# A change to a kernel

A Trainium2 kernel in raw Bass. Each change is traced through the code before it is run; then its result is given, and at the end why.

## The inputs

From the reference program:

~~~python
kernel_name = 'mk_adj_resnorm_d4_adj_r2_0249e4'
~~~

The reference program's inputs, by name, type and shape:

~~~text
x: float32 [8, 1024, 128]
adj: float32 [1024, 1024]
L0_gnn_weight: float32 [128, 128]
L0_gnn_bias: float32 [128]
L1_gnn_q: float32 [128, 128]
L1_gnn_k: float32 [128, 128]
L1_gnn_v: float32 [128, 128]
L2_gnn_g_w: float32 [257]
L2_gnn_g_b: float32 []
L2_gnn_weight: float32 [128, 128]
L2_gnn_bias: float32 [128]
L3_gnn_weight: float32 [3, 1, 128, 128]
L3_gnn_bias: float32 [1, 1, 128]
~~~

## The kernel

This version passes the check below. Parts that the changes do not touch are left out, as marked.

~~~python
import concourse.bass as bass
from concourse import mybir
from contextlib import ExitStack
import numpy as np
F32 = mybir.dt.float32
F16 = mybir.dt.float16
U32 = mybir.dt.uint32
ALU = mybir.AluOpType
ACT = mybir.ActivationFunctionType
AX = mybir.AxisListType
B, N, D = 8, 1024, 128
P = 128
C = N // P
HALF = 512
EPS = 1e-5
NORM_FLOOR = 1e-12
MIN_MAX = 1e-30
POW2_MASK = 0x7F800000
X_UP = 16.0
SUM_UP = 4096.0
SJ_UP = 1024.0
W_DOWN = 1.0 / 32
Q_DOWN = 1.0 / 4
ADJ_UP = 256.0
LAP_UP = 64.0
LO_UP = 2048.0
P_UP = 16.0
Y0_DOWN = 1.0 / 1024
Y2_DOWN = 1.0 / 1024
TANH_CAP = 8.0
ROOT, ARG, SHIFT = 5, 6, 7
LN_ARG = 5
LN_LINKS = 6
END = 4
L2_LINKS = 4
WEIGHTS_AT = 3
V_CHUNKS = 4
AVW = 130
RING = 4
AHEAD = 3
class Count:
    def __init__(self, eng, sem, b, per):
        self.eng, self.sem, self.base, self.per, self.n = eng, sem, b * per, per, 0
    def mark(self, ins):
        ins.then_inc(self.sem, 1)
        self.n += 1
    def wait(self):
        self.eng.wait_ge(self.sem, self.base + self.n)
    def link(self, ins):
        self.mark(ins)
        self.wait()
    def end(self):
        assert self.n == self.per, (self.n, self.per)
class Stage:
    def __init__(self, x3, xq, gr, pq, u, outb, acc):
        self.x3, self.xq, self.gr, self.pq, self.u, self.outb, self.acc = x3, xq, gr, pq, u, outb, acc
def adj_resnorm(nc, x, adj, w0, b0, q, k, v, gw, gb, w2, b2, w3, b3, out):
    ctx = ExitStack()
    with ctx:
        def sb(name, shape, dt=F32):
            return ctx.enter_context(nc.sbuf_tensor(name, shape, dt))
        def ps(name, shape):
            return ctx.enter_context(nc.psum_tensor(name, shape, F32))
        def sem(name):
            return ctx.enter_context(nc.semaphore(name))
# ... lines 66 to 81 left out
        c_w0, c_tanh, c_v, c_l2, c_u, c_o = (coef[:, j:j + 1] for j in range(6))
# ... lines 83 to 89 left out
        gr = sb("gr", [P, 2, N], F16)
# ... lines 91 to 95 left out
        x2 = sb("x2", [P, C, D])
# ... lines 97 to 107 left out
        xq = sb("xq", [P, 2, N], F16)
        pq = sb("pq", [P, C, D])
        u = sb("u", [P, C, D])
        outb = sb("outb", [P, C, D])
# ... lines 112 to 114 left out
        small = sb("small", [P, 5, 8, C])
# ... lines 116 to 120 left out
        r0 = ps("r0", [P, N])
        r1 = ps("r1", [P, N])
        av = ps("av", [P, 3, HALF])
        m7 = ps("m7", [P, HALF])
        r2 = av[:].rearrange("p a n -> p (a n)")[:, 0:N]
        def cd(ap):
            return ap.rearrange("p (c d) -> p c d", c=C)
        z_all = Stage(x3, xq, gr, pq, u, outb, r0)
        z_end = Stage(cd(att[:, 0]), x1T, p_hi[:, 0:2], cd(att[:, 1]), cd(att[:, 2]), cd(att[:, 3]), r1)
# ... lines 130 to 137 left out
        S = {n_: sem(n_) for n_ in names}
        adj_in = [sem(f"adj_in{c}") for c in range(C)]
        block = ctx.enter_context(nc.Block())
        def half(h):
            return slice(h * HALF, (h + 1) * HALF)
        def chunk(c):
            return slice(c * P, (c + 1) * P)
        def half_chunks(h):
            return slice(h * C // 2, (h + 1) * C // 2)
        def is_first(i, n):
            return isinstance(i, int) and i == n
        def iterations(eng, body):
            body(-1, True, False, False, False)
            body(0, True, True, False, False)
            body(1, True, True, True, False)
            body(2, True, True, True, True)
            with eng.Fori(3, B - 1) as i:
                body(i, True, True, True, True)
            body(B - 1, False, True, True, True)
        x_v = x.rearrange("b (c p) d -> b p c d", p=P)
        @block.sync
        def _(sp):
            sp.dma_start(x0[:], x_v[0]).then_inc(S["x_in"], 16)
            adj_v = adj.rearrange("(c p) m -> c p m", p=P)
            for c in range(C):
                sp.dma_start(adj_rows[:, c, :], adj_v[c]).then_inc(adj_in[c], 16)
                if c == 1:
                    for dst, src in ((b0_bc[:], b0), (b2_bc[:], b2), (b3_bc[:], b3.rearrange("a b d -> (a b d)")),
                                     (wj_bc[:], gw[0:D]), (wi_bc[:], gw[D:2 * D]),
                                     (wr_gb[:, 0:1], gw[2 * D:2 * D + 1]), (wr_gb[:, 1:2], gb)):
                        sp.dma_start(dst, src.partition_broadcast(P)).then_inc(S["w_in"], 16)
            out_v = out.rearrange("b (c p) d -> b p c d", p=P)
            def body(i, nxt, cur, prev, last):
                if nxt and cur:
                    sp.wait_ge(S["e0"], i + 1)
                    sp.dma_start(x0[:], x_v[i + 1]).then_inc(S["x_in"], 16)
                if last:
                    sp.wait_ge(S["ln3_a"], i - 1)
                    sp.dma_start(out_v[i - 2], outb[:]).then_inc(S["stored"], 16)
            iterations(sp, body)
            sp.wait_ge(S["ln3_a"], B - 1)
            sp.dma_start(out_v[B - 2], outb[:]).then_inc(S["stored"], 16)
            for h in range(2):
                sp.wait_ge(S["ln3_v"], h + 1)
                sp.wait_ge(S["ln3_a"], B + h)
                sp.dma_start(out_v[B - 1][:, half_chunks(h)], z_end.outb[:, half_chunks(h)]).then_inc(S["stored"], 16)
            sp.wait_ge(S["stored"], 16 * (B + 1))
        @block.gpsimd
        def _(pool):
            nc.gpsimd.memset(ident[:], 0.0).then_inc(S["ident_ok"], 1)
            pool.wait_ge(S["ident_ok"], 1)
            nc.gpsimd.affine_select(out=ident[:], in_=ident[:], compare_op=ALU.not_equal, fill=1.0, base=0,
                                    pattern=[[-1, P]], channel_multiplier=1).then_inc(S["ident_ok"], 1)
            nc.gpsimd.memset(minus_half[:], -0.5).then_inc(S["ident_ok"], 1)
            pool.wait_ge(S["ident_ok"], 3)
            def inverse_root(dst, src):
                return nc.gpsimd.tensor_tensor(dst, src, minus_half[:], ALU.pow)
            def norm_root(k_, b):
                pool.wait_ge(S[f"ln{k_}"], LN_LINKS * b + LN_ARG)
                inverse_root(small[:, k_, ROOT], small[:, k_, ARG]).then_inc(S[f"ln{k_}_r"], 1)
            def body(i, nxt, cur, prev, last):
                if is_first(i, B - 1):
                    return
                if prev:
                    norm_root(2, i - 1)
                if last:
                    norm_root(3, i - 2)
                if is_first(i, 0):
                    norm_root(1, i)
                if is_first(i, -1):
                    pool.wait_ge(S["deg_ok"], C)
                    inverse_root(dis[:], deg[:]).then_inc(S["dis_ok"], 1)
                if nxt:
                    pool.wait_ge(S["e0_c"], 8 * (i + 2))
                    inverse_root(small[:, 4, ROOT], small[:, 4, ARG]).then_inc(S["norm_r"], 1)
                if nxt:
                    norm_root(0, i + 1)
                if prev and cur:
                    norm_root(1, i)
            iterations(pool, body)
            norm_root(2, B - 2)
            norm_root(3, B - 3)
            norm_root(1, B - 1)
            norm_root(2, B - 1)
            norm_root(3, B - 2)
            for h in range(2):
                hc = half_chunks(h)
                pool.wait_ge(S["ln3"], LN_LINKS * (B - 1 + h) + LN_ARG)
                nc.gpsimd.tensor_tensor(small[:, END, ROOT, hc], small[:, END, ARG, hc], minus_half[:, hc],
                                        ALU.pow).then_inc(S["ln3_r"], 1)
        @block.scalar
        def _(act):
            for dst, src in ((q_sb, q), (k_sb, k)):
                act.dma_start(dst, src).then_inc(S["wq_in"], 16)
            for dst, src in ((w0_sb, w0), (v_sb, v), (w2_sb[:], w2)):
                act.dma_start(dst, src).then_inc(S["w_in"], 16)
            act.dma_start(w3_sb, w3.rearrange("k o c d -> c (k o) d")).then_inc(S["w_in"], 16)
            def copy(dst, src, scale=1.0, **more):
                return nc.scalar.activation(dst, src, ACT.Copy, scale=scale, **more)
            def x0_hi(b):
                act.wait_ge(S["x_st"], 5 * (b + 1))
                copy(x0s[:, 0], x0[:], xinv[:]).then_inc(S["x_hi"], 1)
            x0_hi(0)
            for c in range(C):
# ... lines 242 to 244 left out
                copy(adjT[:, :, chunk(c)], src, LO_UP * P_UP).then_inc(S["adj_cp"], 1)
            def degrees(first, last_):
                for c in range(first, last_):
                    copy(junk[:, c * N:(c + 1) * N], adj_rows[:, c, :], accum_out=deg[:, c:c + 1]).then_inc(S["deg_ok"], 1)
            def lap_hi_part(*rows):
                for c in rows:
                    act.wait_ge(S["lap_st"], 2 * (c + 1))
                    copy(lap[:, 0, c, :], (lap_f, lap_g)[c % 2]).then_inc(S["lap_hi"], 1)
            def norm(k_, b, t, first):
                act.wait_ge(S[f"ln{k_}"], LN_LINKS * (b + 1))
                for j in range(first, C):
                    l_ = nc.scalar.activation(t[:, j], t[:, j], ACT.Identity, scale=small[:, k_, ROOT, j:j + 1],
                                              bias=small[:, k_, SHIFT, j:j + 1])
                l_.then_inc(S[f"ln{k_}_a"], 1)
            def copy_x2(b):
                act.wait_ge(S["ln1_v"], b + 1)
                act.wait_ge(S["ln1_a"], b + 1)
                if not is_first(b, 0):
                    act.wait_ge(S["y2_mm"], 2 * b)
                copy(x2s[:, 0], x2[:], X_UP).then_inc(S["x2_hi"], 1)
            def y2_hi(b, h):
                act.wait_ge(S["y2_mm"], 2 * b + h + 1)
                copy(yT[:, 0, half(h)], m7[:], Y2_DOWN).then_inc(S["y2_hi"], 1)
            def x3t_hi(z, b, h):
                act.wait_ge(S["x3t_mm"], 2 * b + h + 1)
                copy(z.xq[:, 0, half(h)], z.acc[:, half(h)], X_UP).then_inc(S["x3t_hi"], 1)
            def r_hi(z, b, h):
                act.wait_ge(S["r_mm"], 2 * b + h + 1)
                copy(z.gr[:, 0, half(h)], r2[:, half(h)], W_DOWN).then_inc(S["r_hi"], 1)
            def p_copy(z, b):
                act.wait_ge(S["p_mm"], b + 1)
                copy(z.pq[:], cd(z.acc[:]), W_DOWN * Q_DOWN).then_inc(S["p_cp"], 1)
            def q_hi(z, b, h):
                act.wait_ge(S["q_ok"], 2 * b + h + 1)
                if h == 0:
                    act.wait_ge(S["u_mm"], b + 1)
                copy(cd(z.xq[:, 0])[:, half_chunks(h)], z.pq[:, half_chunks(h)]).then_inc(S["q_hi"], 1)
            def body(i, nxt, cur, prev, last):
                t8 = i * C
                def y2_half(h):
                    if h == 0:
                        act.wait_ge(S["p0_mm"], 2 * (i + 1))
                    y2_hi(i - 1, h)
                def y0_half(h):
                    act.wait_ge(S["y0_mm"], 2 * (i + 1) + h + 1)
                    if prev and h == 0:
                        act.wait_ge(S["p2_mm"], i)
                    copy(yT[:, 0, half(h)], r1[:, half(h)], Y0_DOWN).then_inc(S["y0_hi"], 1)
                def p_hi_part(t):
                    act.wait_ge(S["pm"], t8 + t + 1)
                    if not (is_first(i, 0) and t < RING):
                        act.wait_ge(S["av_mm"], t8 + t - RING + 1)
                    s = t % RING
                    copy(p_hi[:, s], att[:, s], 1.0 / LO_UP).then_inc(S["ph"], 1)
                if cur:
                    for t in range(C):
                        s = t % RING
                        act.wait_ge(S["s_mm"], t8 + t + 1)
                        if not (is_first(i, 0) and t < RING):
                            act.wait_ge(S["pl"], t8 + t - RING + 1)
                        nc.scalar.activation(att[:, s], (r1, r0)[t % 2][:], ACT.Tanh, scale=c_tanh).then_inc(S["th"], 1)
                        act.wait_ge(S["th"], t8 + t + 1)
                        nc.scalar.activation(att[:, s], att[:, s], ACT.Exp, scale=TANH_CAP).then_inc(S["ex"], 1)
# ... lines 308 to 338 left out
                if prev:
                    if last:
                        act.wait_ge(S["o_mm"], i - 1)
                    for h in range(2):
                        x3t_hi(z_all, i - 1, h)
# ... lines 344 to 354 left out
                if nxt:
                    norm(0, i + 1, x1, V_CHUNKS)
                    for h in range(2):
                        act.wait_ge(S["x1t_mm"], 2 * (i + 1) + h + 1)
                        copy(x1T[:, 0, half(h)], r1[:, half(h)], X_UP).then_inc(S["x1t_hi"], 1)
                if is_first(i, -1):
                    lap_hi_part(0)
# ... lines 362 to 365 left out
                if nxt:
                    for h in range(2):
                        act.wait_ge(S["g_mm"], 2 * (i + 1) + h + 1)
                        if prev and h == 0:
                            act.wait_ge(S["t_mm"], 2 * i)
                        copy(gr[:, 0, half(h)], r2[:, half(h)], W_DOWN).then_inc(S["g_hi"], 1)
                    if is_first(i, -1):
                        lap_hi_part(1)
                    for h in range(2):
                        act.wait_ge(S["v_mm"], 2 * (i + 1) + h + 1)
                        if cur and h == 0:
                            act.wait_ge(S["av_mm"], C * (i + 1))
                        copy(vhi[:, half_chunks(h), 0:D], cd(r1[:])[:, half_chunks(h)], W_DOWN).then_inc(S["v_hi"], 1)
                    act.wait_ge(S["v_hi"], 2 * (i + 2))
                    copy(vhs[:, :, 0:D], vhi[:, :, 0:D], 1.0 / LO_UP).then_inc(S["v_s"], 1)
                if prev and cur:
                    copy_x2(i)
            iterations(act, body)
            y2_hi(B - 2, 1)
            norm(2, B - 2, x3, V_CHUNKS)
            act.wait_ge(S["o_mm"], B - 2)
            for h in range(2):
                x3t_hi(z_all, B - 2, h)
            for h in range(2):
                r_hi(z_all, B - 2, h)
            act.wait_ge(S["q_lo"], 2 * (B - 2))
            p_copy(z_all, B - 2)
            norm(1, B - 1, x2, V_CHUNKS)
            copy_x2(B - 1)
            norm(3, B - 3, outb, 0)
            act.wait_ge(S["p2_mm"], B - 1)
            for h in range(2):
                y2_hi(B - 1, h)
            q_hi(z_all, B - 2, 0)
            norm(2, B - 1, z_end.x3, V_CHUNKS)
            for h in range(2):
                x3t_hi(z_end, B - 1, h)
            q_hi(z_all, B - 2, 1)
            for h in range(2):
                r_hi(z_end, B - 1, h)
            p_copy(z_end, B - 1)
            for h in range(2):
                q_hi(z_end, B - 1, h)
            norm(3, B - 2, outb, 0)
            for h in range(2):
                act.wait_ge(S["ln3"], LN_LINKS * (B + h))
                for j in range(h * C // 2 + 2, (h + 1) * C // 2):
                    l_ = nc.scalar.activation(z_end.outb[:, j], z_end.outb[:, j], ACT.Identity,
                                              scale=small[:, END, ROOT, j:j + 1], bias=small[:, END, SHIFT, j:j + 1])
                l_.then_inc(S["ln3_a"], 1)
        @block.vector
        def _(dve):
            tt = nc.vector.tensor_tensor
            ts = nc.vector.tensor_scalar
            stt = nc.vector.scalar_tensor_tensor
            def row(ap, n=C):
                return ap.unsqueeze(1).to_broadcast([P, n, D])
            def chunk_stats(k_, src, chunks=range(C)):
                for j in chunks:
                    l_ = nc.vector.bn_stats(stats[:, k_, j].rearrange("p a k -> p (a k)"), src[:, j])
                return l_
            def ln_stats(k_, b, src):
                chunk_stats(k_, src).then_inc(S[f"ln{k_}"], 1)
            def ln_arg(k_, b, cs=slice(0, C), at=None):
                ch = Count(dve, S[f"ln{k_}"], b, LN_ARG)
                ch.base, ch.n = LN_LINKS * b, 1
                ch.wait()
                at = k_ if at is None else at
                st, sm = stats[:, at, cs], small[:, at, :, cs]
                me, mo = st[:, :, 0, 1], st[:, :, 1, 1]
                tt(sm[:, 0], me, mo, ALU.add)
                tt(sm[:, 1], me, mo, ALU.subtract)
                ch.link(tt(sm[:, 2], st[:, :, 0, 2], st[:, :, 1, 2], ALU.add))
                tt(sm[:, 3], sm[:, 1], sm[:, 1], ALU.mult)
                ch.link(ts(sm[:, 4], sm[:, 0], -0.5, None, ALU.mult))
                ch.link(stt(sm[:, 0], sm[:, 3], D / 4.0, sm[:, 2], ALU.mult, ALU.add))
                ch.mark(ts(sm[:, ARG], sm[:, 0], 1.0 / D, EPS, ALU.mult, ALU.add))
                ch.end()
            def ln_begin(k_, b, src):
                ln_stats(k_, b, src)
                ln_arg(k_, b)
            def ln_shift(k_, b, cs=slice(0, C), at=None):
                dve.wait_ge(S[f"ln{k_}_r"], b + 1)
                sm = small[:, k_ if at is None else at, :, cs]
                tt(sm[:, SHIFT], sm[:, 4], sm[:, ROOT], ALU.mult).then_inc(S[f"ln{k_}"], 1)
            def ln_norm(k_, b, t):
                dve.wait_ge(S[f"ln{k_}"], LN_LINKS * (b + 1))
                sm = small[:, k_]
                for j in range(V_CHUNKS):
                    l_ = ts(t[:, j], t[:, j], sm[:, ROOT, j:j + 1], sm[:, SHIFT, j:j + 1], ALU.mult, ALU.add)
                l_.then_inc(S[f"ln{k_}_v"], 1)
            nc.vector.memset(ones[:], 1.0)
            nc.vector.memset(one_sj[:, :, 0:1], 1.0)
            nc.vector.memset(vhi[:, :, D:D + 1], 1.0)
            nc.vector.memset(vhs[:, :, D:D + 1], 1.0 / LO_UP).then_inc(S["const_ok"], 1)
            def x0_max(b):
                dve.wait_ge(S["x_in"], 16 * (b + 1))
                nc.vector.tensor_reduce(xmax[:], x0[:].rearrange("p c d -> p (c d)"), AX.X, ALU.max,
                                        apply_absolute_value=True).then_inc(S["x_max"], 1)
            def x0_scale_read(b):
                dve.wait_ge(S["x_sum"], b + 1)
                ts(xpow[:], m7[:, 4:5], MIN_MAX, None, ALU.max).then_inc(S["x_st"], 1)
            def x0_scales(b):
                ch = Count(dve, S["x_st"], b, 5)
                ch.n = 1
                ch.wait()
                ch.link(ts(xpow[:].bitcast(U32), xpow[:].bitcast(U32), POW2_MASK, None, ALU.bitwise_and))
                ch.link(nc.vector.reciprocal(xinv[:], xpow[:]))
                ch.mark(ts(c_y0[:], xpow[:], 1.0 / SUM_UP, None, ALU.mult))
                ch.mark(ts(xinv[:], xinv[:], SUM_UP, None, ALU.mult))
                ch.end()
            def x0_lo(b):
                dve.wait_ge(S["x_hi"], b + 1)
                stt(x0s[:, 1], x0[:], xinv[:], x0s[:, 0], ALU.mult, ALU.subtract).then_inc(S["x_lo"], 1)
            x0_max(0)
            dve.wait_ge(S["qk_t"], 1)
# ... lines 482 to 488 left out
            def weights_max():
                dve.wait_ge(S["w_in"], 16 * 11)
                tt(w3c[:, 2], w3_sb[:, 0], w3_sb[:, 2], ALU.subtract)
                nc.vector.tensor_copy(w3c[:, 0], w3_sb[:, 2])
                nc.vector.tensor_copy(w3c[:, 1], w3_sb[:, 1]).then_inc(S["m_cp"], 1)
                dve.wait_ge(S["m_cp"], 2)
                for j, w in enumerate((w0_sb, m_sb, v_sb, w2_sb[:], w3c.rearrange("p k d -> p (k d)"))):
                    nc.vector.tensor_reduce(wmax[:, j:j + 1], w, AX.X, ALU.max,
                                            apply_absolute_value=True).then_inc(S["w_max"], 1)
# ... lines 498 to 540 left out
            def lap_row(*rows):
                for c in rows:
                    f = (lap_f, lap_g)[c % 2]
                    if c >= 2:
                        dve.wait_ge(S["lap_lo"], c - 1)
                    stt(f, adjT[:, c, :], dis[:, c:c + 1], dis_bc, ALU.mult, ALU.mult).then_inc(S["lap_st"], 1)
                    dve.wait_ge(S["lap_st"], 2 * c + 1)
                    stt(f[:, chunk(c)], ident[:], LAP_UP, f[:, chunk(c)], ALU.mult, ALU.add).then_inc(S["lap_st"], 1)
            def lap_lo_part(*rows):
                for c in rows:
                    dve.wait_ge(S["lap_hi"], c + 1)
                    tt(lap[:, 1, c, :], (lap_f, lap_g)[c % 2], lap[:, 0, c, :], ALU.subtract).then_inc(S["lap_lo"], 1)
            def split_lo(dst, src, scale, hi, name, count):
                dve.wait_ge(S[name + "_hi"], count)
                stt(dst, src, scale, hi, ALU.mult, ALU.subtract).then_inc(S[name + "_lo"], 1)
            def y2_lo(b, h):
                split_lo(yT[:, 1, half(h)], m7[:], Y2_DOWN, yT[:, 0, half(h)], "y2", 2 * b + h + 1)
            def sums_read(b, src):
                dve.wait_ge(S["xx_mm"], b + 1)
                nc.vector.tensor_copy(xs[:, 0:3], src[:, 0:3]).then_inc(S["xb_c"], 1)
            def sums(b):
                ch = Count(dve, S["xb_c"], b, 2)
                ch.n = 1
                ch.wait()
                ts(xb[:, 0], xs[:, 0:1].to_broadcast([P, P]), 1.0 / X_UP, None, ALU.mult)
                ch.link(tt(xs[:, 3:4], xs[:, 1:2], xs[:, 2:3], ALU.add))
                ch.end()
                ts(xb[:, 1], xs[:, 3:4].to_broadcast([P, P]), wjp[:, 3:4], None, ALU.mult).then_inc(S["xb_ok"], 1)
            def l2_read(ch, b, src):
                dve.wait_ge(S["rr_mm"], b + 1)
                nc.vector.tensor_copy(tmp[:, 0], src[:, 0:P])
                ch.mark(tt(r2b[:], src[:, P:2 * P], b2_bc[:], ALU.add))
            def l2_rank_one(ch, z):
                ch.wait()
                for j in range(C):
                    l_ = stt(z.x3[:, j], tmp[:, 0], sig[:, j:j + 1], x2[:, j], ALU.mult, ALU.add)
                ch.mark(l_)
            def l2_row(ch, z):
                ch.wait()
                ch.link(tt(z.x3[:], z.x3[:], row(r2b[:]), ALU.add))
            def l2_end(ch, z, b):
                dve.wait_ge(S["p2_mm"], b + 1)
                ch.link(stt(z.x3[:], cd(z.acc[:]), c_l2, z.x3[:], ALU.mult, ALU.add))
                ch.end()
            def x3t_lo(z, b, h):
                split_lo(z.xq[:, 1, half(h)], z.acc[:, half(h)], X_UP, z.xq[:, 0, half(h)], "x3t", 2 * b + h + 1)
            def r_lo(z, b, h):
                split_lo(z.gr[:, 1, half(h)], r2[:, half(h)], W_DOWN, z.gr[:, 0, half(h)], "r", 2 * b + h + 1)
            def u_part(z, b):
                dve.wait_ge(S["u_mm"], b + 1)
                stt(z.u[:], cd(r2), c_u, row(b3_bc[:]), ALU.mult, ALU.add).then_inc(S["u_ok"], 1)
            def q_part(z, b, h):
                hc = half_chunks(h)
                dve.wait_ge(S["t_mm"], 2 * b + h + 1)
                dve.wait_ge(S["p_cp"], b + 1)
                stt(z.pq[:, hc], cd(z.acc[:])[:, hc], 2.0 * Q_DOWN / LAP_UP, z.pq[:, hc],
                    ALU.mult, ALU.add).then_inc(S["q_ok"], 1)
            def q_lo(z, b, h):
                hc = half_chunks(h)
                dve.wait_ge(S["q_hi"], 2 * b + h + 1)
                tt(cd(z.xq[:, 1])[:, hc], z.pq[:, hc], cd(z.xq[:, 0])[:, hc], ALU.subtract).then_inc(S["q_lo"], 1)
            def row_sums(b):
                ch = Count(dve, S["e1a_c"], b, 2)
                dve.wait_ge(S["av_mm"], C * (b + 1))
                for k_ in range(3):
                    w = min(3, C - 3 * k_)
                    l_ = nc.vector.reciprocal(rsum[:, 3 * k_:3 * k_ + w], av[:, k_, D:D + AVW * (w - 1) + 1:AVW])
                ch.link(l_)
                ch.link(ts(rinv[:], rsum[:, 0:C], c_v, None, ALU.mult))
                ch.end()
            def attention_residual(j):
                o = (j % 3) * AVW
                return stt(x2[:, j], av[:, j // 3, o:o + D], rinv[:, j:j + 1], x1[:, j], ALU.mult, ALU.add)
            def sj_step(ch, b, step):
                if step == 0:
                    dve.wait_ge(S["ln1_a"], b + 1)
                    dve.wait_ge(S["ln1_v"], b + 1)
                    ch.link(tt(tmp[:], x2[:], row(wj_bc[:]), ALU.mult))
                if step == 1:
                    ch.link(nc.vector.tensor_reduce(sj[:], tmp[:], AX.X, ALU.add))
                    nc.vector.tensor_copy(one_sj[:, :, 1], sj[:])
                if step == 2:
                    ch.link(tt(tmp[:], x2[:], row(wi_bc[:]), ALU.mult))
                    tt(one_sj[:, :, 2], sj[:], one_sj[:, :, 1], ALU.subtract)
                if step == 3:
                    ch.link(nc.vector.tensor_reduce(sig[:], tmp[:], AX.X, ALU.add))
                    ch.link(ts(sig[:], sig[:], wr_gb[:, 1:2], None, ALU.add))
                    ch.end()
            def x2_lo(b):
                dve.wait_ge(S["x2_hi"], b + 1)
                stt(x2s[:, 1], x2[:], X_UP, x2s[:, 0], ALU.mult, ALU.subtract).then_inc(S["e1b"], 1)
            def body(i, nxt, cur, prev, last):
                t8 = i * C
                def mask(t):
                    dve.wait_ge(S["ex"], t8 + t + 1)
                    s = t % RING
                    tt(att[:, s], att[:, s], adjT[:, t, :], ALU.mult).then_inc(S["pm"], 1)
                def p_lo_part(t):
                    dve.wait_ge(S["ph"], t8 + t + 1)
                    s = t % RING
                    stt(p_lo[:, s], p_hi[:, s], -LO_UP, att[:, s], ALU.mult, ALU.add).then_inc(S["pl"], 1)
                if prev:
                    l2_ch = Count(dve, S["l2_c"], i - 1, L2_LINKS)
                if cur:
                    sj_ch = Count(dve, S["sj_c"], i, 5)
                def relu_residual():
                    dve.wait_ge(S["fa"], i - 1)
                    if not is_first(i, 2):
                        dve.wait_ge(S["stored"], 16 * (i - 2))
                    stt(outb[:], u[:], 0.0, x3[:], ALU.max, ALU.add).then_inc(S["f_c"], 1)
                def finish_stats():
                    dve.wait_ge(S["f_c"], i - 1)
                    ln_stats(3, i - 2, outb)
# ... lines 654 to 693 left out
                def y0_half(h):
                    split_lo(yT[:, 1, half(h)], r1[:, half(h)], Y0_DOWN, yT[:, 0, half(h)], "y0", 2 * (i + 1) + h + 1)
# ... lines 696 to 734 left out
                    def y_half(h):
                        hc = half_chunks(h)
                        dve.wait_ge(S["p0_mm"], 2 * (i + 1) + h + 1)
                        return stt(x1[:, hc], cd(r1[:])[:, hc], c_y, row(b0_bc[:], C // 2), ALU.mult, ALU.add)
# ... lines 739 to 786 left out
                if is_first(i, -1):
                    dve.wait_ge(S["dbc_mm"], 1)
                    ts(dis_bc, r0[:], -LAP_UP / (LO_UP * P_UP), None, ALU.mult).then_inc(S["diag_ok"], 1)
                    dve.wait_ge(S["diag_ok"], 2)
                if prev:
# ... lines 792 to 804 left out
                def x1t_half(h):
                    split_lo(x1T[:, 1, half(h)], r1[:, half(h)], X_UP, x1T[:, 0, half(h)], "x1t", 2 * (i + 1) + h + 1)
# ... lines 807 to 846 left out
            ln_arg(3, B - 3)
            row_sums(B - 1)
            for j in range(C):
                l_ = attention_residual(j)
                if j == C // 2:
                    ln_shift(2, B - 2)
            l_.then_inc(S["e1a"], 1)
            ln_norm(2, B - 2, x3)
            dve.wait_ge(S["e1a"], B)
            ln_begin(1, B - 1, x2)
            for h in range(2):
                x3t_lo(z_all, B - 2, h)
            ln_shift(3, B - 3)
            ln_shift(1, B - 1)
            ln_norm(1, B - 1, x2)
            for h in range(2):
                r_lo(z_all, B - 2, h)
            sj_ch = Count(dve, S["sj_c"], B - 1, 5)
            sj_step(sj_ch, B - 1, 0)
            x2_lo(B - 1)
            u_part(z_all, B - 2)
            for k_ in range(1, 4):
                sj_step(sj_ch, B - 1, k_)
            y2_lo(B - 1, 0)
            sums_read(B - 1, av[:, 2])
            sums(B - 1)
            l2_ch = Count(dve, S["l2_c"], B - 1, L2_LINKS)
            l2_read(l2_ch, B - 1, av[:, 2])
            dve.wait_ge(S["pl"], C * B)
            l2_rank_one(l2_ch, z_end)
            y2_lo(B - 1, 1)
            l2_row(l2_ch, z_end)
            l2_end(l2_ch, z_end, B - 1)
            ln_begin(2, B - 1, z_end.x3)
            q_part(z_all, B - 2, 0)
            ln_shift(2, B - 1)
            ln_norm(2, B - 1, z_end.x3)
            q_part(z_all, B - 2, 1)
            q_lo(z_all, B - 2, 0)
            for h in range(2):
                x3t_lo(z_end, B - 1, h)
            q_lo(z_all, B - 2, 1)
            for h in range(2):
                r_lo(z_end, B - 1, h)
            u_part(z_end, B - 1)
            for h in range(2):
                q_part(z_end, B - 1, h)
            for h in range(2):
                q_lo(z_end, B - 1, h)
            dve.wait_ge(S["o_mm"], B - 1)
            stt(u[:], cd(r0[:]), c_o, u[:], ALU.mult, ALU.add).then_inc(S["fa"], 1)
            dve.wait_ge(S["fa"], B - 1)
            dve.wait_ge(S["stored"], 16 * (B - 2))
            stt(outb[:], u[:], 0.0, x3[:], ALU.max, ALU.add).then_inc(S["f_c"], 1)
            dve.wait_ge(S["f_c"], B - 1)
            ln_begin(3, B - 2, outb)
            ln_shift(3, B - 2)
            z = z_end
            def end_half(h):
                hc = half_chunks(h)
                dve.wait_ge(S["o_mm"], B + h)
                stt(z.u[:, hc], cd(z.acc[:])[:, hc], c_o, z.u[:, hc], ALU.mult, ALU.add).then_inc(S["fa"], 1)
                dve.wait_ge(S["fa"], B + h)
                stt(z.outb[:, hc], z.u[:, hc], 0.0, z.x3[:, hc], ALU.max, ALU.add).then_inc(S["f_c"], 1)
                dve.wait_ge(S["f_c"], B + h)
                chunk_stats(END, z.outb, range(h * C // 2, (h + 1) * C // 2)).then_inc(S["ln3"], 1)
                ln_arg(3, B - 1 + h, hc, END)
            def end_norm(h):
                hc = half_chunks(h)
                ln_shift(3, B - 1 + h, hc, END)
                dve.wait_ge(S["ln3"], LN_LINKS * (B + h))
                for j in range(h * C // 2, h * C // 2 + 2):
                    l_ = ts(z.outb[:, j], z.outb[:, j], small[:, END, ROOT, j:j + 1], small[:, END, SHIFT, j:j + 1],
                            ALU.mult, ALU.add)
                l_.then_inc(S["ln3_v"], 1)
            for h in range(2):
                end_half(h)
                end_norm(h)
        @block.tensor
        def _(pe):
            mm = nc.tensor.matmul
            pe.wait_ge(S["ident_ok"], 3)
            pe.wait_ge(S["wq_in"], 32)
            nc.tensor.transpose(m7[:, 0:P], q_sb, ident[:])
            nc.tensor.transpose(m7[:, P:2 * P], k_sb, ident[:]).then_inc(S["qk_t"], 1)
            pe.wait_ge(S["qk_c"], 1)
            pe.wait_ge(S["x_max"], 1)
            pe.wait_ge(S["const_ok"], 1)
            mm(m7[:, 4:5], ones[:], xmax[:], start=True, stop=True).then_inc(S["x_sum"], 1)
            mm(m7[:, 2 * P:3 * P], qT, kT, start=True, stop=True).then_inc(S["m_mm"], 1)
            def split_product(dst, s_hi, s_lo, m_hi, m_lo, start, stop):
                mm(dst, s_hi, m_hi, start=start, stop=False, skip_group_check=True)
                mm(dst, s_hi, m_lo, start=False, stop=False, skip_group_check=True)
                return mm(dst, s_lo, m_hi, start=False, stop=stop, skip_group_check=True)
            def transpose_half(dst, src, h):
                for j in range(h * C // 2, (h + 1) * C // 2):
                    l_ = nc.tensor.transpose(dst[:, chunk(j)], src[:, j], ident[:])
                return l_
            def project_half(dst, srcT, w_hi, w_lo, h):
                for j in range(h * C // 2, (h + 1) * C // 2):
                    l_ = split_product(dst[:, chunk(j)], srcT[:, 0, chunk(j)], srcT[:, 1, chunk(j)], w_hi, w_lo, True, True)
                return l_
            def project(dst, srcT, w_hi, w_lo):
                project_half(dst, srcT, w_hi, w_lo, 0)
                return project_half(dst, srcT, w_hi, w_lo, 1)
            def apply_laplacian(dst, src, first, last_):
                for j in range(first, last_):
                    for m in range(C):
                        l_ = split_product(dst[:, chunk(j)], lap[:, 0, m, chunk(j)], lap[:, 1, m, chunk(j)],
                                           src[:, 0, chunk(m)], src[:, 1, chunk(m)], m == 0, m == C - 1)
                return l_
            def adj_x0(h, first=0, last_=C):
                own = [m for m in range(C) if m // (C // 2) == h]
                order = own + [m for m in range(C) if m not in own]
# ... lines 961 to 968 left out
                if last_ == C:
                    l_.then_inc(S["y0_mm"], 1)
            def adj_x2_part(b, part):
                h, m0 = part // 4, 2 * (part % 4)
                if part == 4:
                    pe.wait_ge(S["y2_lo"], 2 * b + 1)
                for m in range(m0, m0 + 2):
                    l_ = split_product(m7[:], x2s[:, 0, m], x2s[:, 1, m], a_hi[:, m, half(h)], a_lo[:, m, half(h)],
                                       m == 0, m == C - 1)
                if part % 4 == 3:
                    l_.then_inc(S["y2_mm"], 1)
            def sum_x2(dst):
                for j in range(C):
                    mm(dst[:, 0:3], x2s[:, 0, j], one_sj[:, j], start=(j == 0), stop=False, skip_group_check=True)
                    l_ = mm(dst[:, 0:2], x2s[:, 1, j], one_sj[:, j, 0:2], start=False, stop=(j == C - 1),
                            skip_group_check=True)
                l_.then_inc(S["xx_mm"], 1)
            def sums_w2(dst, b):
                pe.wait_ge(S["xb_ok"], b + 1)
                mm(dst[:, 0:P], xb[:, 0], w2_sb[:], start=True, stop=True)
                mm(dst[:, P:2 * P], xb[:, 1], w2_sb[:], start=True, stop=True).then_inc(S["rr_mm"], 1)
# ... lines 990 to 1009 left out
            def body(i, nxt, cur, prev, last):
                t8 = i * C
                def scores(t):
                    if t == 0:
                        pe.wait_ge(S["v_lo"], 2 * (i + 1))
                    elif t == 1:
                        if last:
                            pe.wait_ge(S["fa"], i - 1)
                    else:
                        pe.wait_ge(S["th"], t8 + t - 1)
# ... lines 1020 to 1024 left out
                def attend(t):
# ... lines 1026 to 1037 left out
                    l_.then_inc(S["av_mm"], 1)
                def adj_x2(part):
                    if part == 0:
                        pe.wait_ge(S["l2_c"], L2_LINKS * (i - 1) + 1)
                    adj_x2_part(i - 1, part)
                def sums():
                    pe.wait_ge(S["e1b"], i)
                    if last:
                        pe.wait_ge(S["y2_lo"], 2 * (i - 1))
                    sum_x2(m7)
                late = is_first(i, 0) or is_first(i, 1)
# ... lines 1049 to 1053 left out
                if nxt and cur:
                    if last:
                        pe.wait_ge(S["y2_lo"], 2 * (i - 1))
                    pe.wait_ge(S["x_max"], i + 2)
                    mm(m7[:, 4:5], ones[:], xmax[:], start=True, stop=True).then_inc(S["x_sum"], 1)
# ... lines 1059 to 1086 left out
                if prev:
                    pe.wait_ge(S["y2_lo"], 2 * i)
                    if cur:
                        pe.wait_ge(S["th"], t8 + C)
                    elif last:
                        pe.wait_ge(S["fa"], i - 1)
                    project(r0, yT, w2s[:, 0], w2s[:, 1]).then_inc(S["p2_mm"], 1)
                if nxt:
                    if cur:
# ... lines 1096 to 1099 left out
                def layer0_half(h):
                    pe.wait_ge(S["y0_lo"], 2 * (i + 1) + h + 1)
                    project_half(r1, yT, w0s[:, 0], w0s[:, 1], h).then_inc(S["p0_mm"], 1)
                if nxt:
                    if is_first(i, -1):
# ... lines 1105 to 1109 left out
                if prev:
                    pe.wait_ge(S["ln2_v"], i)
                    transpose_half(r0, x3, 0).then_inc(S["x3t_mm"], 1)
                    pe.wait_ge(S["ln2_a"], i)
                    transpose_half(r0, x3, 1).then_inc(S["x3t_mm"], 1)
                if nxt:
                    layer0_half(1)
                if prev:
                    if cur:
                        pe.wait_ge(S["e1a"], i + 1)
                    for h in range(2):
                        pe.wait_ge(S["x3t_lo"], 2 * (i - 1) + h + 1)
                        project_half(r2, xq, w3s[:, 0, 0], w3s[:, 0, 1], h).then_inc(S["r_mm"], 1)
                    project(r0, xq, w3s[:, 1, 0], w3s[:, 1, 1]).then_inc(S["p_mm"], 1)
                    pe.wait_ge(S["r_lo"], 2 * i - 1)
                    project_half(r2, xq, w3s[:, 2, 0], w3s[:, 2, 1], 0)
                    pe.wait_ge(S["r_lo"], 2 * i)
                    project_half(r2, xq, w3s[:, 2, 0], w3s[:, 2, 1], 1).then_inc(S["u_mm"], 1)
                    pe.wait_ge(S["p_cp"], i)
                    if is_first(i, 1):
                        pe.wait_ge(S["lap_lo"], C)
                    apply_laplacian(r0, gr, 0, C // 2).then_inc(S["t_mm"], 1)
                    apply_laplacian(r0, gr, C // 2, C - 1)
                if is_first(i, -1):
# ... lines 1134 to 1137 left out
                if nxt:
                    pe.wait_ge(S["ln0_v"], i + 2)
                    transpose_half(r1, x1, 0).then_inc(S["x1t_mm"], 1)
                    pe.wait_ge(S["ln0_a"], i + 2)
                    transpose_half(r1, x1, 1).then_inc(S["x1t_mm"], 1)
                if prev:
                    apply_laplacian(r0, gr, C - 1, C).then_inc(S["t_mm"], 1)
                if nxt:
                    if prev:
                        pe.wait_ge(S["u_ok"], i)
                    for h in range(2):
                        pe.wait_ge(S["x1t_lo"], 2 * (i + 1) + h + 1)
                        split_product(r2[:, half(h)], ms[:, 0], ms[:, 1], x1T[:, 0, half(h)], x1T[:, 1, half(h)],
                                      True, True).then_inc(S["g_mm"], 1)
                    for h in range(2):
                        project_half(r1, x1T, vs[:, 0], vs[:, 1], h).then_inc(S["v_mm"], 1)
                if prev:
                    pe.wait_ge(S["q_lo"], 2 * i)
                    apply_laplacian(r0, xq, 0, C).then_inc(S["o_mm"], 1)
            def x3_t(z, b):
                pe.wait_ge(S["ln2_v"], b + 1)
                transpose_half(z.acc, z.x3, 0).then_inc(S["x3t_mm"], 1)
                pe.wait_ge(S["ln2_a"], b + 1)
                transpose_half(z.acc, z.x3, 1).then_inc(S["x3t_mm"], 1)
            def r_product(z, b):
                for h in range(2):
                    pe.wait_ge(S["x3t_lo"], 2 * b + h + 1)
                    project_half(r2, z.xq, w3s[:, 0, 0], w3s[:, 0, 1], h).then_inc(S["r_mm"], 1)
            def p_u_products(z, b):
                project(z.acc, z.xq, w3s[:, 1, 0], w3s[:, 1, 1]).then_inc(S["p_mm"], 1)
                pe.wait_ge(S["r_lo"], 2 * b + 1)
                project_half(r2, z.xq, w3s[:, 2, 0], w3s[:, 2, 1], 0)
                pe.wait_ge(S["r_lo"], 2 * b + 2)
                project_half(r2, z.xq, w3s[:, 2, 0], w3s[:, 2, 1], 1).then_inc(S["u_mm"], 1)
            iterations(pe, body)
            pe.wait_ge(S["y2_lo"], 2 * (B - 1))
            pe.wait_ge(S["th"], C * B)
            project(r0, yT, w2s[:, 0], w2s[:, 1]).then_inc(S["p2_mm"], 1)
            x3_t(z_all, B - 2)
            pe.wait_ge(S["e1a"], B)
            r_product(z_all, B - 2)
            p_u_products(z_all, B - 2)
            pe.wait_ge(S["e1b"], B)
            for part in range(4):
                adj_x2_part(B - 1, part)
            pe.wait_ge(S["sj_c"], 5 * B)
            sum_x2(av[:, 2])
            pe.wait_ge(S["p_cp"], B - 1)
            apply_laplacian(r0, gr, 0, 1)
            for part in range(4, 8):
                adj_x2_part(B - 1, part)
            sums_w2(av[:, 2], B - 1)
            apply_laplacian(r0, gr, 1, 2)
            pe.wait_ge(S["y2_lo"], 2 * B)
            project(r1, yT, w2s[:, 0], w2s[:, 1]).then_inc(S["p2_mm"], 1)
            apply_laplacian(r0, gr, 2, C // 2).then_inc(S["t_mm"], 1)
            apply_laplacian(r0, gr, C // 2, C).then_inc(S["t_mm"], 1)
            x3_t(z_end, B - 1)
            pe.wait_ge(S["u_ok"], B - 1)
            r_product(z_end, B - 1)
            p_u_products(z_end, B - 1)
            pe.wait_ge(S["p_cp"], B)
            for h in range(2):
                apply_laplacian(r1, z_end.gr, h * C // 2, (h + 1) * C // 2).then_inc(S["t_mm"], 1)
            pe.wait_ge(S["q_lo"], 2 * (B - 1))
            apply_laplacian(r0, xq, 0, C).then_inc(S["o_mm"], 1)
            pe.wait_ge(S["q_lo"], 2 * B)
            for h in range(2):
                apply_laplacian(r1, z_end.xq, h * C // 2, (h + 1) * C // 2).then_inc(S["o_mm"], 1)
_INS = ["x", "adj", "L0_gnn_weight", "L0_gnn_bias", "L1_gnn_q", "L1_gnn_k", "L1_gnn_v", "L2_gnn_g_w", "L2_gnn_g_b",
        "L2_gnn_weight", "L2_gnn_bias", "L3_gnn_weight", "L3_gnn_bias"]
def kernel(**inputs):
    import numpy as _np
    import concourse.bacc as _bacc
    from concourse import mybir as _mybir
    from concourse.bass_utils import run_bass_kernel_spmd as _run
    nc = _bacc.Bacc("TRN2", target_bir_lowering=False, num_devices=1)
    arrays, args = {}, []
    for name in _INS:
        a = _np.ascontiguousarray(inputs[name])
        if a.ndim == 0:
            a = a.reshape(1)
        arrays[f"in_{name}"] = a
        args.append(nc.dram_tensor(f"in_{name}", a.shape, _mybir.dt.from_np(a.dtype), kind="ExternalInput").ap())
    args.append(nc.dram_tensor("out_0", (B, N, D), _mybir.dt.float32, kind="ExternalOutput").ap())
    adj_resnorm(nc, *args)
    r = _run(nc, [arrays], core_ids=[0])
    return r.results[0]["out_0"]
~~~

## The check

Each version is built for the chip and then run in the instruction-level simulator with its race detector on. The run must end, and the outputs must be finite and agree with the reference within bounds. A version can fail by a data race, a semaphore race, a deadlock, NaN or inf, wrong values, a read of memory that it has not written, or a refusal by the build. The simulator fills memory that was never written with NaN and refuses most reads of bytes that still belong to an earlier tile.

## Change 1, to the kernel above

~~~diff
--- before.py
+++ after.py
@@ -31,6 +31,7 @@
 ROOT, ARG, SHIFT = 5, 6, 7
 LN_ARG = 5
 LN_LINKS = 6
+END_PARTS = ((0, 6), (6, 8))
 END = 4
 L2_LINKS = 4
 WEIGHTS_AT = 3
@@ -177,10 +178,10 @@
             iterations(sp, body)
             sp.wait_ge(S["ln3_a"], B - 1)
             sp.dma_start(out_v[B - 2], outb[:]).then_inc(S["stored"], 16)
-            for h in range(2):
+            for h, (first, end) in enumerate(END_PARTS):
                 sp.wait_ge(S["ln3_v"], h + 1)
                 sp.wait_ge(S["ln3_a"], B + h)
-                sp.dma_start(out_v[B - 1][:, half_chunks(h)], z_end.outb[:, half_chunks(h)]).then_inc(S["stored"], 16)
+                sp.dma_start(out_v[B - 1][:, first:end], z_end.outb[:, first:end]).then_inc(S["stored"], 16)
             sp.wait_ge(S["stored"], 16 * (B + 1))
         @block.gpsimd
         def _(pool):
@@ -220,9 +221,9 @@
             norm_root(1, B - 1)
             norm_root(2, B - 1)
             norm_root(3, B - 2)
-            for h in range(2):
-                hc = half_chunks(h)
-                pool.wait_ge(S["ln3"], LN_LINKS * (B - 1 + h) + LN_ARG)
+            for h, part in enumerate(END_PARTS):
+                hc = slice(*part)
+                pool.wait_ge(S["ln3"], LN_LINKS * (B - 1) + LN_ARG * (h + 1))
                 nc.gpsimd.tensor_tensor(small[:, END, ROOT, hc], small[:, END, ARG, hc], minus_half[:, hc],
                                         ALU.pow).then_inc(S["ln3_r"], 1)
         @block.scalar
@@ -386,12 +387,12 @@
             act.wait_ge(S["o_mm"], B - 2)
             for h in range(2):
                 x3t_hi(z_all, B - 2, h)
+            norm(1, B - 1, x2, V_CHUNKS)
+            copy_x2(B - 1)
             for h in range(2):
                 r_hi(z_all, B - 2, h)
             act.wait_ge(S["q_lo"], 2 * (B - 2))
             p_copy(z_all, B - 2)
-            norm(1, B - 1, x2, V_CHUNKS)
-            copy_x2(B - 1)
             norm(3, B - 3, outb, 0)
             act.wait_ge(S["p2_mm"], B - 1)
             for h in range(2):
@@ -407,9 +408,9 @@
             for h in range(2):
                 q_hi(z_end, B - 1, h)
             norm(3, B - 2, outb, 0)
-            for h in range(2):
-                act.wait_ge(S["ln3"], LN_LINKS * (B + h))
-                for j in range(h * C // 2 + 2, (h + 1) * C // 2):
+            for h, (first, end) in enumerate(END_PARTS):
+                act.wait_ge(S["ln3"], LN_LINKS * (B - 1) + 2 * LN_ARG + 1 + h)
+                for j in range((first + end) // 2, end):
                     l_ = nc.scalar.activation(z_end.outb[:, j], z_end.outb[:, j], ACT.Identity,
                                               scale=small[:, END, ROOT, j:j + 1], bias=small[:, END, SHIFT, j:j + 1])
                 l_.then_inc(S["ln3_a"], 1)
@@ -426,9 +427,9 @@
                 return l_
             def ln_stats(k_, b, src):
                 chunk_stats(k_, src).then_inc(S[f"ln{k_}"], 1)
-            def ln_arg(k_, b, cs=slice(0, C), at=None):
+            def ln_arg(k_, b, cs=slice(0, C), at=None, before=0):
                 ch = Count(dve, S[f"ln{k_}"], b, LN_ARG)
-                ch.base, ch.n = LN_LINKS * b, 1
+                ch.base, ch.n = LN_LINKS * b + before, 1
                 ch.wait()
                 at = k_ if at is None else at
                 st, sm = stats[:, at, cs], small[:, at, :, cs]
@@ -444,9 +445,9 @@
             def ln_begin(k_, b, src):
                 ln_stats(k_, b, src)
                 ln_arg(k_, b)
-            def ln_shift(k_, b, cs=slice(0, C), at=None):
+            def ln_shift(k_, b):
                 dve.wait_ge(S[f"ln{k_}_r"], b + 1)
-                sm = small[:, k_ if at is None else at, :, cs]
+                sm = small[:, k_]
                 tt(sm[:, SHIFT], sm[:, 4], sm[:, ROOT], ALU.mult).then_inc(S[f"ln{k_}"], 1)
             def ln_norm(k_, b, t):
                 dve.wait_ge(S[f"ln{k_}"], LN_LINKS * (b + 1))
@@ -859,22 +860,22 @@
             ln_shift(3, B - 3)
             ln_shift(1, B - 1)
             ln_norm(1, B - 1, x2)
+            x2_lo(B - 1)
             for h in range(2):
                 r_lo(z_all, B - 2, h)
             sj_ch = Count(dve, S["sj_c"], B - 1, 5)
-            sj_step(sj_ch, B - 1, 0)
-            x2_lo(B - 1)
-            u_part(z_all, B - 2)
-            for k_ in range(1, 4):
+            for k_ in range(3):
                 sj_step(sj_ch, B - 1, k_)
             y2_lo(B - 1, 0)
+            sj_step(sj_ch, B - 1, 3)
+            u_part(z_all, B - 2)
             sums_read(B - 1, av[:, 2])
             sums(B - 1)
             l2_ch = Count(dve, S["l2_c"], B - 1, L2_LINKS)
             l2_read(l2_ch, B - 1, av[:, 2])
             dve.wait_ge(S["pl"], C * B)
+            y2_lo(B - 1, 1)
             l2_rank_one(l2_ch, z_end)
-            y2_lo(B - 1, 1)
             l2_row(l2_ch, z_end)
             l2_end(l2_ch, z_end, B - 1)
             ln_begin(2, B - 1, z_end.x3)
@@ -902,26 +903,29 @@
             ln_begin(3, B - 2, outb)
             ln_shift(3, B - 2)
             z = z_end
-            def end_half(h):
-                hc = half_chunks(h)
+            def end_part(h, first, end):
+                hc = slice(first, end)
                 dve.wait_ge(S["o_mm"], B + h)
                 stt(z.u[:, hc], cd(z.acc[:])[:, hc], c_o, z.u[:, hc], ALU.mult, ALU.add).then_inc(S["fa"], 1)
                 dve.wait_ge(S["fa"], B + h)
                 stt(z.outb[:, hc], z.u[:, hc], 0.0, z.x3[:, hc], ALU.max, ALU.add).then_inc(S["f_c"], 1)
                 dve.wait_ge(S["f_c"], B + h)
-                chunk_stats(END, z.outb, range(h * C // 2, (h + 1) * C // 2)).then_inc(S["ln3"], 1)
-                ln_arg(3, B - 1 + h, hc, END)
-            def end_norm(h):
-                hc = half_chunks(h)
-                ln_shift(3, B - 1 + h, hc, END)
-                dve.wait_ge(S["ln3"], LN_LINKS * (B + h))
-                for j in range(h * C // 2, h * C // 2 + 2):
+                chunk_stats(END, z.outb, range(first, end)).then_inc(S["ln3"], 1)
+                ln_arg(3, B - 1, hc, END, LN_ARG * h)
+            def end_norm(h, first, end):
+                dve.wait_ge(S["ln3_r"], B + h)
+                sm = small[:, END, :, first:end]
+                links = LN_LINKS * (B - 1) + 2 * LN_ARG + 1 + h
+                tt(sm[:, SHIFT], sm[:, 4], sm[:, ROOT], ALU.mult).then_inc(S["ln3"], 1)
+                dve.wait_ge(S["ln3"], links)
+                for j in range(first, (first + end) // 2):
                     l_ = ts(z.outb[:, j], z.outb[:, j], small[:, END, ROOT, j:j + 1], small[:, END, SHIFT, j:j + 1],
                             ALU.mult, ALU.add)
                 l_.then_inc(S["ln3_v"], 1)
-            for h in range(2):
-                end_half(h)
-                end_norm(h)
+            for h, part in enumerate(END_PARTS):
+                end_part(h, *part)
+            for h, part in enumerate(END_PARTS):
+                end_norm(h, *part)
         @block.tensor
         def _(pe):
             mm = nc.tensor.matmul
@@ -1163,8 +1167,9 @@
                 for h in range(2):
                     pe.wait_ge(S["x3t_lo"], 2 * b + h + 1)
                     project_half(r2, z.xq, w3s[:, 0, 0], w3s[:, 0, 1], h).then_inc(S["r_mm"], 1)
-            def p_u_products(z, b):
+            def p_product(z):
                 project(z.acc, z.xq, w3s[:, 1, 0], w3s[:, 1, 1]).then_inc(S["p_mm"], 1)
+            def u_product(z, b):
                 pe.wait_ge(S["r_lo"], 2 * b + 1)
                 project_half(r2, z.xq, w3s[:, 2, 0], w3s[:, 2, 1], 0)
                 pe.wait_ge(S["r_lo"], 2 * b + 2)
@@ -1176,34 +1181,36 @@
             x3_t(z_all, B - 2)
             pe.wait_ge(S["e1a"], B)
             r_product(z_all, B - 2)
-            p_u_products(z_all, B - 2)
+            p_product(z_all)
             pe.wait_ge(S["e1b"], B)
             for part in range(4):
                 adj_x2_part(B - 1, part)
+            u_product(z_all, B - 2)
+            pe.wait_ge(S["p_cp"], B - 1)
+            apply_laplacian(r0, gr, 0, 1)
             pe.wait_ge(S["sj_c"], 5 * B)
             sum_x2(av[:, 2])
-            pe.wait_ge(S["p_cp"], B - 1)
-            apply_laplacian(r0, gr, 0, 1)
             for part in range(4, 8):
                 adj_x2_part(B - 1, part)
             sums_w2(av[:, 2], B - 1)
-            apply_laplacian(r0, gr, 1, 2)
+            apply_laplacian(r0, gr, 1, 3)
             pe.wait_ge(S["y2_lo"], 2 * B)
             project(r1, yT, w2s[:, 0], w2s[:, 1]).then_inc(S["p2_mm"], 1)
-            apply_laplacian(r0, gr, 2, C // 2).then_inc(S["t_mm"], 1)
+            apply_laplacian(r0, gr, 3, C // 2).then_inc(S["t_mm"], 1)
             apply_laplacian(r0, gr, C // 2, C).then_inc(S["t_mm"], 1)
             x3_t(z_end, B - 1)
             pe.wait_ge(S["u_ok"], B - 1)
             r_product(z_end, B - 1)
-            p_u_products(z_end, B - 1)
+            p_product(z_end)
+            u_product(z_end, B - 1)
             pe.wait_ge(S["p_cp"], B)
             for h in range(2):
                 apply_laplacian(r1, z_end.gr, h * C // 2, (h + 1) * C // 2).then_inc(S["t_mm"], 1)
             pe.wait_ge(S["q_lo"], 2 * (B - 1))
             apply_laplacian(r0, xq, 0, C).then_inc(S["o_mm"], 1)
             pe.wait_ge(S["q_lo"], 2 * B)
-            for h in range(2):
-                apply_laplacian(r1, z_end.xq, h * C // 2, (h + 1) * C // 2).then_inc(S["o_mm"], 1)
+            for first, end in END_PARTS:
+                apply_laplacian(r1, z_end.xq, first, end).then_inc(S["o_mm"], 1)
 _INS = ["x", "adj", "L0_gnn_weight", "L0_gnn_bias", "L1_gnn_q", "L1_gnn_k", "L1_gnn_v", "L2_gnn_g_w", "L2_gnn_g_b",
         "L2_gnn_weight", "L2_gnn_bias", "L3_gnn_weight", "L3_gnn_bias"]
 def kernel(**inputs):
~~~

### Trace

**Step 1. The diff, hunk by hunk.**
- Constant: `END_PARTS = ((0, 6), (6, 8))`.
- sync: the two final stores take chunks 0:6 and 6:8 of `z_end.outb`.
- gpsimd: the last two roots use the same parts; `ln3` thresholds change.
- scalar: `norm(1, B - 1)` and `copy_x2(B - 1)` move ahead of `r_hi` and `p_copy`; the final norms use the new parts.
- vector helpers: `ln_arg` gains `before`; `ln_shift` loses `cs` and `at`.
- vector tail: `x2_lo`, `sj_step`, `u_part` and `y2_lo(B - 1, 1)` are reordered.
- vector end: `end_part` for both parts, then `end_norm` for both.
- tensor: `p_u_products` is split, `u_product` moves after four `adj_x2_part` calls, and `r0` Laplacian pieces are regrouped.
- tensor end: the last `r1` Laplacian runs 0..6, then 6..8.

**Step 2. Store counts.** `ln3_a` reaches 7 from `norm(3, 0..6)`, then 8 and 9. `sp` waits for 8 and 9. `ln3_v` rises only in `end_norm`, to 1 and 2. Stores number 6 in the loop, one for B-2, and 2 at the end, so `16 * (B + 1)` = 144 is exact. Chunks 0:6 and 6:8 cover all eight.

**Step 3. `ln3` values at the end.** Seven batches leave 42.
- Part 0: stats give 43. `ln_arg` has base 42, n = 1, waits for 43, links 44, 45, 46, and marks 47. The assertion sees 5 == 5.
- Part 1: stats give 48. The base is 42 + 5 = 47, the first wait is 48, and the mark gives 52.
- Pool waits for 42 + 5 = 47 and 42 + 10 = 52.
- Shifts: 53, then 54. `links` is 42 + 10 + 1 + h = 53 and 54, and scalar waits for the same.

Could a shift stand in for the mark that Pool awaits? The vector engine alone raises `ln3`, and the Trainium skill states that its queue is strict FIFO. Shift 0 comes after the mark of 52, and shift 1 needs `ln3_r` >= 9, hence Pool past 52. The counts hold.

**Step 4. Bytes of the split normalisation.** `small[:, END, :, 0:6]` and `[6:8]` are disjoint, so part 1's arithmetic cannot overwrite part 0's roots. The vector engine normalises chunks 0..2 and 6, and scalar 3..5 and 7. Both wait for the matching shift, which follows the `f_c` wait on the `outb` write. `ln_shift` has no remaining caller with extra arguments in the printed tail.

**Step 5. Scalar reordering: a cycle?** `norm(1, 7)` waits for `ln1` >= 48. The vector engine reaches `ln_shift(1, 7)` after `x3t_lo(z_all, 6, h)`, which needs the `x3t_hi` that scalar issued earlier. `copy_x2(7)` waits for `ln1_v` and `ln1_a` 8 and `y2_mm` 14, all reachable without `r_hi`. The tensor engine issues `r_product` and `p_product` before its `e1b` wait. `x2_lo` needs only `x2_hi`. Then `r_hi` and `r_lo` proceed. No cycle.

**Step 6. `u_product` later.** Does anything change `xq` before it is read? `q_hi(z_all, 6, 0)` has `act.wait_ge(S["u_mm"], b + 1)`. Are both halves of `gr` ready for `apply_laplacian(r0, gr, 0, 1)`? `u_product` first waits for `r_lo` 13 and 14, and `p_cp` 7 protects `r0`. The split 0..1, 1..3, 3..4, 4..8 covers every chunk once, and the first `t_mm` still follows chunk 3.

**Step 7. Vector tail.** Steps 0 to 2 of `sj_step` make their links, then `y2_lo(7, 0)` waits for `y2_hi` 15. That follows parts 0..3, which do not need `sj_c`. Step 3 then completes `sj_c` = 40 before `u_part`, and the tensor engine takes `sum_x2(av[:, 2])` after that wait. The unlinked `one_sj[:, :, 2]` write precedes step 3's links in FIFO order. `tmp` is reused by `l2_read` after step 3's waits.

`y2_lo(7, 1)` comes after `l2_read`. The tensor engine issues parts 4..7 after `y2_lo` 15 and `sums_w2` after `xb_ok`, so neither waits on the moved item. `y2_lo` writes `yT` and `l2_rank_one` writes `att[:, 0]`: disjoint.

Step 7 said nothing of `r2`. `u_product` writes `av` banks 0 and 1, while the sums use bank 2. `r_product(z_end)` waits for `u_ok` 7, so the later `u_part` is still protected.

**Step 8. The last product in `r1`.** `r1` is `[P, 1024]` fp32, 4096 bytes per partition, two banks. Each 128-column chunk takes 512 bytes: chunks 0..3 fill the first bank, 4..7 the second. The old parts were exactly the two banks.

The new tensor code is:

`for first, end in END_PARTS: apply_laplacian(r1, z_end.xq, first, end).then_inc(S["o_mm"], 1)`

Trip 0 writes chunks 0..5 and raises `o_mm` to 8. Trip 1 starts at once on chunks 6 and 7, columns 768..1023, in the second bank: 2 * 8 * 3 = 48 matmuls over all four quadrants. No wait stands between the trips.

The vector engine has `dve.wait_ge(S["o_mm"], B + h)`, which is 8 for h = 0, then `stt(z.u[:, hc], cd(z.acc[:])[:, hc], ...)` with `hc` = 0:6. It reads columns 0..767, so chunks 4 and 5, columns 512..767, lie in the second bank on all 128 partitions.

Does any line hold the tensor engine until this read ends? Its last earlier wait is `q_lo` >= 16, met before trip 0. Does any line hold the read until trip 1 ends? That needs `o_mm` 9, which only `end_part(1)` awaits. Nothing orders them.

**Step 9. Are disjoint columns enough?** The Trainium skill page "PSUM — Partial Sum Buffer" says a tensor-engine write and a vector read in one bank and quadrant at once collide even at disjoint columns: an error is raised and the reader mostly gets wrong data. `first_mm` on chunk 6 clears bits only, so the bytes of 4 and 5 survive; the conflict is the access itself.

Could timing keep them apart? Between `o_mm` 7 and 8 the tensor engine has 6 * 24 = 144 matmuls, which leaves the vector engine time to finish batch 6's chain. Once `o_mm` is 8, the 48 matmuls start with the read. If the vector engine is late, order still rests on luck.

**Step 10. Contrast with other accesses.** `x3t_lo` reads one half of `z.acc` while the other bank is written; `q_part` for each half follows its `t_mm`. Those are bank-aligned. The 6/2 split is the only changed access that crosses a bank boundary.

**Step 11. Left-out lines.** Parts of `body`, `scores`, `attend`, `adj_x0` and the weight preparation are left out. None can stand between the fully printed final tensor loop and `end_part`.

**Step 12. Weighing.** Counts, assertions and moved work hold, and no cycle appears. The one fault is the unordered sharing of `r1`'s second bank: matmuls into chunks 6 and 7 against the vector read of chunks 4 and 5. The bytes are disjoint, so a detector working on bytes alone would stay silent, but the check counts bank conflicts as races. The forecast is a data race of the PSUM bank kind.

Verdict before the run: it fails with a data race (chance of passing: 20 in 100).

### Result

The version failed with a data race.

~~~text
PsumBankConflict: PSUM bank conflict (core 0): DVE READ(r1) and the earlier PE WRITE(r1) both use PSUM bank 3, partitions 0-31, and nothing orders them: the earlier instruction is PE instruction #7418 and engine DVE is only synchronized with PE instructions through #7396.
Prior Instruction I-7663 :  PE Matmult out=[dt.float32@r1_set+768:[[1024, 128], [1, 128]]] in=[dt.float16@x1T_set+896:[[2048, 128], [1, 128]], dt.float16@lap_set+7936:[[16384, 128], [1, 128]]] start_tensor_calc=False stop_tensor_calc=False tile_size=(128, 128) tile_position=(0, 0) 
Current Instruction I-2666 : DVE TensorScalarPtr wait:S[o_mm]>=8 out=[dt.float32@att_set+2048:[[4096, 128], [1, 768]]] in=[dt.float32@r1_set:[[1024, 128], [1, 768]], dt.float32@coef_set+5:[[8, 128], [1, 1]], dt.float32@att_set+2048:[[4096, 128], [1, 768]]] op0=AluOpType.mult reverse0=False op1=AluOpType.add reverse1=False apply_transpose=False is_tensor_scalar_addr=False is_scalar_tensor_tensor=True is_tensor_tensor_scan=False negate_second_output=False  update:S[fa]++1
~~~

## Trying a fix

Steps 8 and 9 found it: PE #7418, the 22nd matmul after #7396, is trip 1's write at `r1` column 768, and the DVE read is `end_part(0)`'s 768 columns after `o_mm` 8. Trip 1 must wait until `fa` reaches 8, which that read raises.

~~~diff
--- before.py
+++ after.py
@@ -1211,4 +1211,6 @@
             pe.wait_ge(S["q_lo"], 2 * B)
             for first, end in END_PARTS:
+                if first:
+                    pe.wait_ge(S["fa"], B)
                 apply_laplacian(r1, z_end.xq, first, end).then_inc(S["o_mm"], 1)
 _INS = ["x", "adj", "L0_gnn_weight", "L0_gnn_bias", "L1_gnn_q", "L1_gnn_k", "L1_gnn_v", "L2_gnn_g_w", "L2_gnn_g_b",
~~~

The new wait puts chunks 6 and 7 after the read of bank 3. The read needs only `o_mm` 8, raised by trip 0, so no cycle forms. `fa` reaches 9 only after `o_mm` 9, hence after the new wait. The 6/2 parts stay, and the last matmuls can still overlap the vector engine's later work on part 0. A fault hidden elsewhere in the reordered tail is the main remaining risk. Chance of passing: 88 in 100.

The patched version passed the check.

The pass confirms that the wait on `fa` orders the read before the next writes to the shared bank; the patched version was not run on a chip. It cures the fault and keeps the 6/2 parts, but gives up the overlap of chunks 6 and 7 with that read. "Trip 1 must wait" is too strong: part 1 could instead go to `m7`, whose readers finish before `y2_lo` reaches 16, with `end_part` reading part 1 there; that version was not run.

## Why change 1 failed

The rule that two engines must not use one PSUM bank and quadrant at once, disjoint columns included, comes from the Trainium skill's PSUM page. Before the change each part was exactly one bank of `r1`, so no write shared a bank with a released part. By that page a chip is harmed if the accesses overlap: `PSUM_COLLISION` and mostly wrong read data. No chip run is shown.

The trace in hindsight. The trace's forecast was right. Step 8 decided it, with step 9 supplying the bank rule.

Step 10 holds: the regrouped `apply_laplacian(r0, gr, 1, 3)` and `apply_laplacian(r0, gr, 3, C // 2)` each stay in the first bank of `r0`.

Step 7 checked the `tmp` and `r2` reuse without every neighbouring wait quoted, and step 9's timing remark is an estimate, not run. The patched version keeps the moved work and new counts, which supports steps 3 to 7 in the simulator.

To carry over. When a PSUM result is handed over in parts of a new size, convert the split to 2 KiB banks and check that each write into a bank and quadrant shared with a part already released to a reader waits until that read has ended, or that the read waits until that write has ended.
